# Four conditioned residual layers with gated feed-forward, LoRA and routed expert stages

A Trainium2 kernel in raw Bass, and a series of changes to it. Each change is traced through the code, then its result is given.

The kernel keeps all 2048 tokens in `x_all` and runs four residual layers over them, each in `G = 4` groups of 512 tokens. The sync engine loads tiles and stores the result, GpSimd prepares the conditioning operands and some residual additions, the tensor engine makes all matrix products, the scalar engine evaluates activations and evacuates PSUM, and the vector engine does routing, hi/lo splits and residual sums. Buffers such as `cT`, `t1`, `wT` and the eight PSUM banks are reused from group to group. Each engine has its own instruction queue, and semaphores that count finished steps per group order every hand-over between engines. Inside the vector engine, the dependent steps of the routing are ordered by the same kind of count, through `link`.

## The inputs

The reference program's inputs, by name, type and shape:

~~~text
x: float32 [64, 32, 512]
cond_128: float32 [64, 128]
fside_S_0: float32 [32]
L0_cond_W0: float32 [128, 128]
L0_cond_b0: float32 [128]
L0_cond_W1: float32 [128, 128]
L0_cond_b1: float32 [128]
L0_cond_W2: float32 [128, 8]
L0_cond_b2: float32 [8]
L0_cond_weight: float32 [8, 32, 32, 1]
L0_cond_bias_k: float32 [8, 32]
L0_ffn_W_gate: float16 [1792, 512]
L0_ffn_W_up: float16 [1792, 512]
L0_ffn_W_down: float16 [512, 1792]
L1_cond_weight: float32 [32, 8, 9]
L1_cond_c_weight: float32 [32, 128]
L1_ffn_W_base: float32 [512, 512]
L1_ffn_b_base: float32 [512]
L1_ffn_W_router: float32 [8, 512]
L1_ffn_A_stack: float32 [8, 16, 512]
L1_ffn_B_stack: float32 [8, 512, 16]
L2_cond_W0: float32 [128, 128]
L2_cond_b0: float32 [128]
L2_cond_W1: float32 [128, 128]
L2_cond_b1: float32 [128]
L2_cond_W2: float32 [128, 8]
L2_cond_b2: float32 [8]
L2_cond_weight: float32 [8, 32, 32, 1]
L2_cond_bias_k: float32 [8, 32]
L2_ffn_router_weight: float32 [64, 512]
L2_ffn_router_bias: float32 [64]
L2_ffn_expert_bias: float32 [64, 512]
L3_cond_W0: float32 [128, 128]
L3_cond_b0: float32 [128]
L3_cond_W1: float32 [128, 128]
L3_cond_b1: float32 [128]
L3_cond_W2: float32 [128, 8]
L3_cond_b2: float32 [8]
L3_cond_weight: float32 [8, 32, 32, 1]
L3_cond_bias_k: float32 [8, 32]
L3_ffn_weight: float32 [512, 512]
L3_ffn_bias: float32 [512]
L3_ffn_gate_w: float32 [8, 512]
L3_ffn_in_channel_scale: float32 [8, 512]
L3_ffn_out_channel_scale: float32 [8, 512]
~~~

## The kernel

This version passes the check below.

~~~python
from contextlib import ExitStack
import concourse.bass as bass
from concourse import mybir
F32 = mybir.dt.float32
F32R = mybir.dt.float32r
ALU = mybir.AluOpType
ACT = mybir.ActivationFunctionType
AX = mybir.AxisListType.X
P = 128
D = 512
S = D // P
ROWS = 32
NB = 64
TB = P // ROWS
NT = NB // TB
GT = 4
G = NT // GT
GB = GT * TB
TOK = GT * P
K = 8
HID = 128
FF = 1792
M = FF // P
E1, RANK, TOP1 = 8, 16, 2
LORA_SCALE = 32.0 / RANK
AR = E1 * RANK + E1
E2, TOP2 = 64, 8
E3 = 8
NPAD = 96
TAPS, PAD = 9, 4
CB = 3
ds = bass.ds
def build(nc, A, out):
    ctx = ExitStack()
    with ctx:
        def sb(name, shape, dt=F32):
            return ctx.enter_context(nc.sbuf_tensor(name, shape, dt))
        def sem(name):
            return ctx.enter_context(nc.semaphore(name))
        x_all = sb("x_all", [P, NT, D])
        xs = sb("xs", [P, GT, D])
        cT = sb("cT", [P, S, TOK])
        c_hi = sb("c_hi", [P, S, TOK], F32R)
        c_lo = sb("c_lo", [P, S, TOK], F32R)
        silu = sb("silu", [P, 2, TOK])
        hff = sb("hff", [P, 2, TOK])
        h_hi = sb("h_hi", [P, 2, TOK], F32R)
        h_lo = sb("h_lo", [P, 2, TOK], F32R)
        agg = sb("agg", [P, 3, NT, ROWS])
        prod = sb("prod", [P, GT, K, ROWS])
        wk = sb("wk", [P, 3, K, ROWS])
        kbias = sb("kbias", [P, 3, ROWS])
        kb_att = sb("kb_att", [P, 3, TB, ROWS])
        bmask = sb("bmask", [P, TB])
        tmask = sb("tmask", [P, NT])
        blk = sb("blk", [P, GT, P])
        rbias = sb("rbias", [P, GB * ROWS])
        bias_bc = sb("bias_bc", [P, TOK])
        ones = sb("ones", [P, P])
        ident = sb("ident", [P, P])
        w0 = sb("w0", [P, 3, 2 * HID + K + 2])
        b2 = sb("b2", [NB, 3 * K])
        condT = sb("condT", [P, NB])
        cwT = sb("cwT", [P, ROWS])
        fside = sb("fside", [P, ROWS])
        selrep = sb("selrep", [NB, P])
        jmask = sb("jmask", [NB, NT * K])
        h1 = sb("h1", [P, 3, NB])
        h2 = sb("h2", [P, 3, NB])
        att = sb("att", [NB, 3, K])
        att_m = sb("att_m", [NB, 3, NT * K])
        att_bc = sb("att_bc", [P, 3, NT * K])
        attT = sb("attT", [P, 3, TB])
        st0 = sb("st0", [NB, 2, 3])
        stg = sb("stg", [P, GB, P + 2])
        wconv = sb("wconv", [P, CB, P])
        scrap = sb("scrap", [P, 1])
        stat = sb("stat", [P, 4, GT])
        m8 = sb("m8", [P, GT, 8])
        t8 = sb("t8", [P, GT, 8])
        with ExitStack() as first:
            wgu = first.enter_context(nc.sbuf_tensor("wgu", [P, M, 2 * S * P], F32R))
            wdn = first.enter_context(nc.sbuf_tensor("wdn", [P, M, D], F32R))
        lg = sb("lg", [P, GT, E2])
        ex = sb("ex", [P, GT, E2])
        rest = sb("rest", [P, GT, E2])
        wbase = sb("wbase", [P, S, D])
        war = sb("war", [P, S, AR])
        wlb = sb("wlb", [P, D])
        bbase = sb("bbase", [P, D])
        hm = sb("hm", [P, GT, P])
        hmT = sb("hmT", [P, TOK])
        wr2 = sb("wr2", [P, S, NPAD])
        wr3 = sb("wr3", [P, S, NPAD])
        rb2 = sb("rb2", [P, E2])
        eb2 = sb("eb2", [P, D])
        wsg = sb("wsg", [P, S * D])
        bias3 = sb("bias3", [P, D])
        inc3 = sb("inc3", [P, D])
        outc3 = sb("outc3", [P, D])
        t1 = sb("t1", [P, GT, D])
        osc = sb("osc", [P, GT, D])
        neg = osc[:].rearrange("p j n -> p (j n)")
        wcat = sb("wcat", [P, GT, P])
        rcat = sb("rcat", [P, GT, P])
        eb_hi = sb("eb_hi", [P, D], F32R)
        eb_lo = sb("eb_lo", [P, D], F32R)
        sgn = sb("sgn", [P, S, D], F32R)
        in_hi = sb("in_hi", [P, D], F32R)
        in_lo = sb("in_lo", [P, D], F32R)
        out_hi = sb("out_hi", [P, D], F32R)
        out_lo = sb("out_lo", [P, D], F32R)
        wT = sb("wT", [P, TOK], F32R)
        ps = ctx.enter_context(nc.psum_tensor("ps", [P, 8, 512], F32))
        def bank(i):
            return ps[:, i, :]
        def acc(j):
            return bank(j)
        s_small = sem("s_small")
        s_x = sem("s_x")
        s_w0 = [sem(f"s_w0_{m}") for m in range(M)]
        s_conv = sem("s_conv")
        s_l1w = sem("s_l1w")
        s_l23w = sem("s_l23w")
        s_ones = sem("s_ones")
        s_pad = sem("s_pad")
        s_mlp = sem("s_mlp")
        s_gelu = sem("s_gelu")
        s_att = sem("s_att")
        s_aexp = sem("s_aexp")
        s_abc = sem("s_abc")
        s_abcv = sem("s_abcv")
        s_agg = [sem(f"s_agg{i}") for i in range(3)]
        s_dv = sem("s_dv")
        s_pl = sem("s_pl")
        s_xs = [sem(f"s_xs{i}") for i in range(4)]
        s_prep = [sem(f"s_prep{i}") for i in range(4)]
        s_bmm = [sem(f"s_bmm{i}") for i in range(4)]
        s_bbc = [sem(f"s_bbc{i}") for i in range(4)]
        s_cmm = [sem(f"s_cmm{i}") for i in range(4)]
        s_c = [sem(f"s_c{i}") for i in range(4)]
        s_y = [sem(f"s_y{i}") for i in range(4)]
        s_acc = [sem(f"s_acc{i}") for i in range(4)]
        s_chi, s_clo = sem("s_chi"), sem("s_clo")
        s_gate, s_up = sem("s_gate"), sem("s_up")
        s_silu, s_h, s_hhi, s_hlo = sem("s_silu"), sem("s_h"), sem("s_hhi"), sem("s_hlo")
        s_ar, s_lg1, s_ex1, s_hm = sem("s_ar"), sem("s_lg1"), sem("s_ex1"), sem("s_hm")
        s_tr1, s_hmT, s_xb1 = sem("s_tr1"), sem("s_hmT"), sem("s_xb1")
        s_r2, s_lg2, s_ex2, s_wc = sem("s_r2"), sem("s_lg2"), sem("s_ex2"), sem("s_wc")
        s_ct, s_t1, s_px = sem("s_ct"), sem("s_t1"), sem("s_px")
        s_tr2, s_wT = sem("s_tr2"), sem("s_wT")
        s_split = sem("s_split")
        s_r3, s_lg3, s_ex3, s_rc = sem("s_r3"), sem("s_lg3"), sem("s_ex3"), sem("s_rc")
        s_tr3, s_rT, s_in, s_os, s_osc = sem("s_tr3"), sem("s_rT"), sem("s_in"), sem("s_os"), sem("s_osc")
        s_xm, s_xhi, s_xlo = sem("s_xm"), sem("s_xhi"), sem("s_xlo")
        s_xb3, s_f3 = sem("s_xb3"), sem("s_f3")
        s_out = sem("s_out")
        NSMALL = 12
        block = ctx.enter_context(nc.Block())
        COND = {0: 0, 2: 1, 3: 2}
        @block.sync
        def _(sp):
            small = [(w0[:], A["mlp"]), (condT[:], A["condT"]), (b2[:], A["b2"]), (selrep[:], A["selrep"]),
                     (jmask[:], A["jmask"]), (wk[:], A["wk"]), (kbias[:], A["kbias"]), (ident[:], A["ident"]),
                     (cwT[:], A["cwT"]), (fside[:], A["fside"]), (tmask[:], A["tmask"]), (bmask[:], A["bmask"])]
            for dst, src in small:
                sp.dma_start(dst, src).then_inc(s_small, 16)
            xd = A["x"].rearrange("(j p) n -> p j n", p=P)
            sp.dma_start(xs[:], xd[:, 0:GT, :]).then_inc(s_xs[0], 16)
            sp.dma_start(x_all[:], xd).then_inc(s_x, 16)
            sp.dma_start(wconv[:], A["wconv"]).then_inc(s_conv, 16)
            with sp.Fori(1, G) as g:
                sp.wait_ge(s_cmm[0], g * S)
                sp.dma_start(xs[:], xd[:, ds(g * GT, GT), :]).then_inc(s_xs[0], 16)
            sp.wait_ge(s_up, G * M)
            for dst, src in ((war, "war"), (wbase, "wbase"), (bbase, "bbase"), (wlb, "wlb")):
                sp.dma_start(dst[:], A[src]).then_inc(s_l1w, 16)
            sp.wait_ge(s_pad, 1)
            for g in range(G):
                sp.wait_ge(s_y[0], (g + 1) * GT)
                sp.wait_ge(s_cmm[1], g * GT)
                for s in range(S):
                    for b in range(TB):
                        src = x_all[b * ROWS:(b + 1) * ROWS, ds(g * GT, GT), s * P:(s + 1) * P]
                        dst = stg[s * ROWS:(s + 1) * ROWS, b:GB:TB, 1:P + 1]
                        sp.dma_start(dst, src).then_inc(s_xs[1], 16)
            for dst, src in ((wr2[:], "wr2"), (rb2[:], "rb2"), (eb2[:], "eb2"), (wr3[:], "wr3"), (wsg[:], "wsg"),
                             (bias3[:], "bias3"), (inc3[:], "inc3"), (outc3[:], "outc3")):
                sp.dma_start(dst, A[src]).then_inc(s_l23w, 16)
            for l, last in ((2, 0), (3, 2)):
                sp.wait_ge(s_cmm[last], G * S)
                for g in range(G):
                    sp.wait_ge(s_y[l - 1], (g + 1) * GT)
                    sp.wait_ge(s_cmm[l], g * S)
                    sp.dma_start(xs[:], x_all[:, ds(g * GT, GT), :]).then_inc(s_xs[l], 16)
            od = out.rearrange("(j p) n -> p j n", p=P)
            with sp.Fori(0, G) as g:
                sp.wait_ge(s_y[3], (g + 1) * GT)
                sp.dma_start(od[:, ds(g * GT, GT), :], x_all[:, ds(g * GT, GT), :]).then_inc(s_out, 16)
            sp.wait_ge(s_out, 16 * G)
        @block.gpsimd
        def _(pool):
            pool.memset(ones[:], 1.0).then_inc(s_ones, 1)
            pool.memset(stg[:, :, 0:P + 2:P + 1], 0.0).then_inc(s_pad, 1)
            for m in range(M):
                pool.dma_start(wgu[:, m, :], A["wgu"][m]).then_inc(s_w0[m], 16)
                pool.dma_start(wdn[:, m, :], A["wdn"][m]).then_inc(s_w0[m], 16)
            chain = [0]
            def step(ins):
                chain[0] += 1
                ins.then_inc(s_pl, 1)
                pool.wait_ge(s_pl, chain[0])
            def mix(i, q):
                a = att_bc[:, i, q * GT * K:(q + 1) * GT * K].rearrange("p (j k) -> p j k", k=K)
                step(pool.tensor_tensor(prod[:], a.unsqueeze(3).broadcast_to([P, GT, K, ROWS]),
                                        wk[:, i].unsqueeze(1).broadcast_to([P, GT, K, ROWS]), ALU.mult))
                for n in (4, 2):
                    step(pool.tensor_tensor(prod[:, :, 0:n], prod[:, :, 0:n], prod[:, :, n:2 * n], ALU.add))
                pool.tensor_tensor(agg[:, i, q * GT:(q + 1) * GT], prod[:, :, 0], prod[:, :, 1],
                                   ALU.add).then_inc(s_agg[i], 1)
                pool.wait_ge(s_agg[i], q + 1)
            def prepare(l, g):
                if l == 1:
                    pool.wait_ge(s_cmm[0], G * S)
                    pool.wait_ge(s_bmm[1], g)
                    pool.tensor_tensor(rbias[:].rearrange("p (b o) -> p b o", o=ROWS),
                                       condT[:, ds(g * GB, GB)].unsqueeze(2).broadcast_to([P, GB, ROWS]),
                                       cwT[:].unsqueeze(1).broadcast_to([P, GB, ROWS]),
                                       ALU.mult).then_inc(s_prep[1], 1)
                    return
                i = COND[l]
                pool.wait_ge(s_bmm[l], g)
                pool.tensor_tensor(rbias[:].rearrange("p (j n) -> p j n", j=GT),
                                   kb_att[:, i].rearrange("p b o -> p (b o)").unsqueeze(1).broadcast_to([P, GT, P]),
                                   tmask[:, ds(g * GT, GT)].unsqueeze(2).broadcast_to([P, GT, P]),
                                   ALU.mult).then_inc(s_prep[l], 1)
                pool.wait_ge(s_cmm[l], g * S)
                pool.tensor_tensor(blk[:].rearrange("p j (b o) -> p j b o", b=TB),
                                   agg[:, i, ds(g * GT, GT)].unsqueeze(2).broadcast_to([P, GT, TB, ROWS]),
                                   bmask[:].unsqueeze(1).unsqueeze(3).broadcast_to([P, GT, TB, ROWS]),
                                   ALU.mult).then_inc(s_prep[l], 1)
            pool.wait_ge(s_small, 16 * NSMALL)
            pool.wait_ge(s_ones, 1)
            pool.wait_ge(s_abcv, 6)
            for i in range(3):
                ins = pool.tensor_tensor(kb_att[:, i], kbias[:, i].unsqueeze(1).broadcast_to([P, TB, ROWS]),
                                         attT[:, i].unsqueeze(2).broadcast_to([P, TB, ROWS]), ALU.mult)
            step(ins)
            mix(0, 0)
            prepare(0, 0)
            for q in range(1, G):
                mix(0, q)
            with pool.Fori(1, G) as g:
                prepare(0, g)
            for i in (1, 2):
                for q in range(G):
                    mix(i, q)
            prepare(1, 0)
            def base_bias(g):
                pool.wait_ge(s_l1w, 64)
                pool.wait_ge(s_xs[1], 256 * (g + 1))
                xg = x_all[:, ds(g * GT, GT), :]
                pool.tensor_tensor(xg, xg, bbase[:].unsqueeze(1).broadcast_to([P, GT, D]),
                                   ALU.add).then_inc(s_xb1, 1)
            with pool.Fori(1, G) as g:
                base_bias(g - 1)
                prepare(1, g)
            base_bias(G - 1)
            pool.wait_ge(s_bmm[1], G)
            prepare(2, 0)
            def add_scaled(g):
                for j in range(GT):
                    pool.wait_ge(s_t1, g * GT + j + 1)
                    pool.wait_ge(s_xs[2], (g + 1) * 16)
                    xg = x_all[:, ds(g * GT + j, 1), :]
                    pool.tensor_tensor(xg, xg, t1[:, j:j + 1, :], ALU.add).then_inc(s_px, 1)
            with pool.Fori(1, G) as g:
                prepare(2, g)
                add_scaled(g - 1)
            add_scaled(G - 1)
            prepare(3, 0)
            def bias_3(g):
                pool.wait_ge(s_xs[3], 16 * (g + 1))
                xg = x_all[:, ds(g * GT, GT), :]
                pool.tensor_tensor(xg, xg, bias3[:].unsqueeze(1).broadcast_to([P, GT, D]), ALU.add).then_inc(s_xb3, 1)
            def finish_3(g):
                for j in range(GT):
                    pool.wait_ge(s_f3, g * GT + j + 1)
                    xg = x_all[:, ds(g * GT + j, 1), :]
                    pool.tensor_tensor(xg, xg, t1[:, j:j + 1, :], ALU.add).then_inc(s_y[3], 1)
            bias_3(0)
            prepare(3, 1)
            with pool.Fori(1, G - 1) as g:
                bias_3(g)
                pool.wait_ge(s_xb3, g)
                finish_3(g - 1)
                prepare(3, g + 1)
            bias_3(G - 1)
            pool.wait_ge(s_xb3, G - 1)
            finish_3(G - 2)
            pool.wait_ge(s_xb3, G)
            finish_3(G - 1)
        @block.tensor
        def _(pe):
            def mm(o, l, r, start=True, stop=True):
                return pe.matmul(o, l, r, start=start, stop=stop)
            pe.wait_ge(s_small, 16 * NSMALL)
            for i in range(3):
                mm(bank(0)[:, i * NB:(i + 1) * NB], w0[:, i, 0:HID], condT[:]).then_inc(s_mlp, 1)
            for i in range(3):
                pe.wait_ge(s_gelu, i + 1)
                mm(bank(1)[:, i * NB:(i + 1) * NB], w0[:, i, HID:2 * HID], h1[:, i]).then_inc(s_mlp, 1)
            for i in range(3):
                pe.wait_ge(s_gelu, 4 + i)
                mm(bank(2)[0:NB, i * K:(i + 1) * K], h2[:, i], w0[:, i, 2 * HID:2 * HID + K]).then_inc(s_mlp, 1)
            for i in range(3):
                pe.wait_ge(s_att, 7 + i)
                mm(bank(3)[:, i * NT * K:(i + 1) * NT * K], selrep[:], att_m[:, i]).then_inc(s_abc, 1)
                mm(bank(4)[:, i * TB:(i + 1) * TB], att_m[:, i], selrep[:, 0:P:ROWS]).then_inc(s_abc, 1)
            def cond(l, g, banks, before):
                pe.wait_ge(s_prep[l], 2 * g + 1)
                before[0]()
                mm(bank(banks[0]), ones[:], rbias[:]).then_inc(s_bmm[l], 1)
                pe.wait_ge(s_xs[l], 16 * (g + 1))
                pe.wait_ge(s_prep[l], 2 * g + 2)
                for s in range(S):
                    before[1 + s]()
                    for j in range(GT):
                        ins = mm(bank(banks[1 + s])[:, j * P:(j + 1) * P], xs[:, j, s * P:(s + 1) * P], blk[:, j])
                    ins.then_inc(s_cmm[l], 1)
            def nothing():
                pass
            def gate_up(g, m):
                n = g * M + m
                if m == 0:
                    pe.wait_ge(s_clo, S * (g + 1))
                else:
                    pe.wait_ge(s_w0[m], 32)
                if m >= 2:
                    pe.wait_ge(s_h, n - 1)
                b = 4 + 2 * (m % 2)
                for u, done in ((0, s_gate), (1, s_up)):
                    for s in range(S):
                        w = wgu[:, m, (u * S + s) * P:(u * S + s + 1) * P]
                        for c in (c_hi, c_lo):
                            ins = mm(bank(b + u), w, c[:, s], start=s == 0 and c is c_hi, stop=s == S - 1 and c is c_lo)
                    ins.then_inc(done, 1)
            def down(g, m):
                pe.wait_ge(s_hlo, g * M + m + 1)
                if m == 0:
                    pe.wait_ge(s_y[0], g * GT)
                for j in range(GT):
                    cols = slice(j * P, (j + 1) * P)
                    mm(acc(j), h_hi[:, m % 2, cols], wdn[:, m], start=m == 0, stop=False)
                    ins = mm(acc(j), h_lo[:, m % 2, cols], wdn[:, m], start=False, stop=m == M - 1)
                    if m == M - 1:
                        ins.then_inc(s_acc[0], 1)
            def layer0(g, more):
                for m in range(M):
                    gate_up(g, m)
                    if m >= 1:
                        down(g, m - 1)
                if more:
                    cond(0, g + 1, [5, 4, 5, 6, 7],
                         [lambda: pe.wait_ge(s_h, g * M + M - 1), nothing,
                          lambda: pe.wait_ge(s_bbc[0], g + 2),
                          lambda: pe.wait_ge(s_h, g * M + M), nothing])
                down(g, M - 1)
            pe.wait_ge(s_ones, 1)
            pe.wait_ge(s_abcv, 6)
            cond(0, 0, [5, 4, 5, 6, 7], [nothing, nothing, lambda: pe.wait_ge(s_bbc[0], 1), nothing, nothing])
            pe.wait_ge(s_w0[0], 32)
            with pe.Fori(0, G - 1) as g:
                layer0(g, True)
            layer0(G - 1, False)
            def conv_bias(g, first):
                pe.wait_ge(s_prep[1], g + 1)
                pe.wait_ge(s_hm, g)
                mm(bank(7), ones[:], rbias[:]).then_inc(s_bmm[1], 1)
            def conv(g, j):
                if j == 0:
                    pe.wait_ge(s_xs[1], 256 * (g + 1))
                if j == GT - 1:
                    pe.wait_ge(s_bbc[1], g + 1)
                for b in range(TB):
                    for c in range(CB):
                        ins = mm(bank(4 + j)[:, b * P:(b + 1) * P], stg[:, j * TB + b, c:c + P], wconv[:, c],
                                 start=c == 0, stop=c == CB - 1)
                ins.then_inc(s_cmm[1], 1)
            def lora_a_router(g):
                pe.wait_ge(s_l1w, 64)
                for j in range(GT):
                    pe.wait_ge(s_c[1], GT * g + GT)
                    for s in range(S):
                        ins = mm(bank(4 + j)[:, 0:AR], cT[:, s, j * P:(j + 1) * P], war[:, s], s == 0, s == S - 1)
                ins.then_inc(s_ar, 1)
            def base(g):
                pe.wait_ge(s_y[1], GT * g)
                for j in range(GT):
                    for s in range(S):
                        mm(acc(j), cT[:, s, j * P:(j + 1) * P], wbase[:, s], s == 0, False)
            def turn_hm(g):
                for j in range(GT):
                    ins = pe.transpose(bank(4)[:, j * P:(j + 1) * P], hm[:, j], ident[:])
                ins.then_inc(s_tr1, 1)
            def lora_b(g):
                pe.wait_ge(s_hmT, g + 1)
                for j in range(GT):
                    mm(acc(j), hmT[:, j * P:(j + 1) * P], wlb[:], False, True).then_inc(s_acc[1], 1)
            pe.wait_ge(s_conv, 16)
            pe.wait_ge(s_pad, 1)
            pe.wait_ge(s_h, G * M)
            pe.wait_ge(s_y[0], G * GT)
            conv_bias(0, True)
            for j in range(GT):
                conv(0, j)
            def layer1(g, more):
                lora_a_router(g)
                base(g)
                if more:
                    conv_bias(g + 1, False)
                    for j in range(GT - 1):
                        conv(g + 1, j)
                    pe.wait_ge(s_c[1], GT * (g + 1) + 1)
                else:
                    pe.wait_ge(s_hm, g + 1)
                turn_hm(g)
                if more:
                    conv(g + 1, GT - 1)
                lora_b(g)
            with pe.Fori(0, G - 1) as g:
                layer1(g, True)
            layer1(G - 1, False)
            def cond2(g):
                cond(2, g, [5, 6, 7, 5, 4],
                     [nothing, nothing, nothing, lambda: pe.wait_ge(s_bbc[2], g + 1), lambda: pe.wait_ge(s_lg2, g)])
            def router2(g):
                pe.wait_ge(s_c[2], S * (g + 1))
                pe.wait_ge(s_y[2], GT * g)
                for j in range(GT):
                    for s in range(S):
                        ins = mm(bank(4)[:, j * P:j * P + NPAD], cT[:, s, j * P:(j + 1) * P], wr2[:, s], s == 0, s == S - 1)
                ins.then_inc(s_r2, 1)
            def turn_c(g):
                pe.wait_ge(s_t1, GT * g)
                for j in range(GT):
                    for s in range(S):
                        ins = pe.transpose(acc(j)[:, s * P:(s + 1) * P], cT[:, s, j * P:(j + 1) * P], ident[:])
                    ins.then_inc(s_ct, 1)
            MIX = [5, 7, 4, 6]
            def layer2(g, more):
                router2(g)
                turn_c(g)
                if more:
                    cond2(g + 1)
                pe.wait_ge(s_wc, g + 1)
                if more:
                    pe.wait_ge(s_c[2], S * (g + 2))
                for j in range(GT):
                    ins = pe.transpose(bank(6)[:, j * P:(j + 1) * P], wcat[:, j], ident[:])
                ins.then_inc(s_tr2, 1)
                pe.wait_ge(s_wT, g + 1)
                for j in range(GT):
                    mm(bank(MIX[j]), wT[:, j * P:(j + 1) * P], eb_hi[:], True, False)
                    mm(bank(MIX[j]), wT[:, j * P:(j + 1) * P], eb_lo[:], False, True).then_inc(s_acc[2], 1)
            cond2(0)
            pe.wait_ge(s_l23w, 16 * 8)
            pe.wait_ge(s_y[1], G * GT)
            pe.wait_ge(s_split, 4)
            with pe.Fori(0, G - 1) as g:
                layer2(g, True)
            layer2(G - 1, False)
            def cond3(g):
                pe.wait_ge(s_xm, S * g)
                cond(3, g, [5, 4, 5, 6, 7], [nothing, nothing, lambda: pe.wait_ge(s_bbc[3], g + 1), nothing, nothing])
            def router3(g):
                pe.wait_ge(s_c[3], S * (g + 1))
                for j in range(GT):
                    for s in range(S):
                        ins = mm(bank(4)[:, j * P:j * P + NPAD], cT[:, s, j * P:(j + 1) * P], wr3[:, s], s == 0, s == S - 1)
                ins.then_inc(s_r3, 1)
            def sign_product(g):
                pe.wait_ge(s_xlo, S * (g + 1))
                for j in range(GT):
                    pe.wait_ge(s_osc, GT * g + j + 1)
                    for s in range(S):
                        cols = slice(j * P, (j + 1) * P)
                        mm(acc(j), c_hi[:, s, cols], sgn[:, s], s == 0, False)
                        ins = mm(acc(j), c_lo[:, s, cols], sgn[:, s], False, s == S - 1)
                    ins.then_inc(s_acc[3], 1)
            def scales(g):
                pe.wait_ge(s_rc, g + 1)
                for j in range(GT):
                    ins = pe.transpose(bank(5)[:, j * P:(j + 1) * P], rcat[:, j], ident[:])
                ins.then_inc(s_tr3, 1)
                pe.wait_ge(s_rT, g + 1)
                for s in range(S):
                    mm(bank(4 + s), in_hi[:, s * P:(s + 1) * P], wT[:]).then_inc(s_in, 1)
                for j in range(GT):
                    pe.wait_ge(s_f3, GT * (g - 1) + j + 1) if not (isinstance(g, int) and g == 0) else None
                    mm(acc(j), wT[:, j * P:(j + 1) * P], out_hi[:]).then_inc(s_os, 1)
            pe.wait_ge(s_y[2], G * GT)
            pe.wait_ge(s_split, 8)
            cond3(0)
            router3(0)
            scales(0)
            cond3(1)
            with pe.Fori(1, G - 1) as g:
                router3(g)
                sign_product(g - 1)
                scales(g)
                cond3(g + 1)
            router3(G - 1)
            sign_product(G - 2)
            scales(G - 1)
            sign_product(G - 1)
        @block.scalar
        def _(act):
            act.wait_ge(s_small, 16 * NSMALL)
            for n, (src, dst) in enumerate(((bank(0), h1), (bank(1), h2))):
                act.wait_ge(s_mlp, 3 * n + 3)
                for i in range(3):
                    b = w0[:, i, 2 * HID + K + n:2 * HID + K + n + 1]
                    act.activation(dst[:, i], src[:, i * NB:(i + 1) * NB], ACT.Gelu, bias=b).then_inc(s_gelu, 1)
            act.wait_ge(s_att, 3)
            act.activation(att[:], att[:], ACT.Exp).then_inc(s_aexp, 1)
            act.wait_ge(s_abc, 6)
            for i in range(3):
                act.activation(att_bc[:, i], bank(3)[:, i * NT * K:(i + 1) * NT * K], ACT.Copy).then_inc(s_abcv, 1)
                act.activation(attT[:, i], bank(4)[:, i * TB:(i + 1) * TB], ACT.Copy).then_inc(s_abcv, 1)
            def bias(l, g, b):
                act.wait_ge(s_bmm[l], g + 1)
                act.wait_ge(s_c[l], g * S)
                act.activation(bias_bc[:], bank(b), ACT.Copy).then_inc(s_bbc[l], 1)
            def split_c(g):
                for s in range(S):
                    act.wait_ge(s_c[0], S * g + s + 1)
                    act.activation(c_hi[:, s], cT[:, s], ACT.Copy).then_inc(s_chi, 1)
            def layer0(g, more):
                for m in range(M):
                    n = g * M + m
                    act.wait_ge(s_gate, n + 1)
                    act.activation(silu[:, m % 2], bank(4 + 2 * (m % 2)), ACT.Silu).then_inc(s_silu, 1)
                    act.wait_ge(s_h, n + 1)
                    act.activation(h_hi[:, m % 2], hff[:, m % 2], ACT.Copy).then_inc(s_hhi, 1)
                if more:
                    bias(0, g + 1, 5)
                    split_c(g + 1)
            bias(0, 0, 5)
            split_c(0)
            with act.Fori(0, G - 1) as g:
                layer0(g, True)
            layer0(G - 1, False)
            def exp(s_in, s_done, g, width):
                act.wait_ge(s_in, g + 1)
                act.activation(ex[:, :, 0:width], lg[:, :, 0:width], ACT.Exp).then_inc(s_done, 1)
            def layer1(g):
                exp(s_lg1, s_ex1, g, E1)
                act.wait_ge(s_tr1, g + 1)
                act.activation(hmT[:], bank(4), ACT.Copy).then_inc(s_hmT, 1)
            with act.Fori(0, G) as g:
                layer1(g)
            act.wait_ge(s_c[1], G * GT)
            bias(2, 0, 5)
            def layer2(g, more):
                exp(s_lg2, s_ex2, g, E2)
                if more:
                    bias(2, g + 1, 5)
                act.wait_ge(s_wc, g + 1)
                act.wait_ge(s_px, GT * g)
                for j in range(GT):
                    act.wait_ge(s_ct, GT * g + j + 1)
                    act.activation(t1[:, j], acc(j), ACT.Copy, scale=stat[:, 3, j:j + 1]).then_inc(s_t1, 1)
                act.wait_ge(s_tr2, g + 1)
                act.activation(wT[:], bank(6), ACT.Copy).then_inc(s_wT, 1)
            with act.Fori(0, G - 1) as g:
                layer2(g, True)
            layer2(G - 1, False)
            def scales(g):
                exp(s_lg3, s_ex3, g, E3)
                act.wait_ge(s_tr3, g + 1)
                act.activation(wT[:], bank(5), ACT.Copy).then_inc(s_rT, 1)
                for s in range(S):
                    act.wait_ge(s_xm, S * g + s + 1)
                    act.activation(c_hi[:, s], cT[:, s], ACT.Copy).then_inc(s_xhi, 1)
                for j in range(GT):
                    act.wait_ge(s_os, GT * g + j + 1)
                    act.activation(osc[:, j], acc(j), ACT.Copy).then_inc(s_osc, 1)
            act.wait_ge(s_acc[2], G * GT)
            bias(3, 0, 5)
            scales(0)
            bias(3, 1, 5)
            with act.Fori(1, G - 1) as g:
                scales(g)
                bias(3, g + 1, 5)
            scales(G - 1)
        @block.vector
        def _(dve):
            def tt(o, a, b, op):
                return dve.tensor_tensor(o, a, b, op)
            flat = att[:].rearrange("b i k -> b (i k)")
            dve.wait_ge(s_small, 16 * NSMALL)
            dve.wait_ge(s_mlp, 9)
            tt(flat, bank(2)[0:NB, 0:3 * K], b2[:], ALU.add).then_inc(s_att, 1)
            dve.wait_ge(s_att, 1)
            dve.tensor_reduce(st0[:, 0], att[:], AX, ALU.max).then_inc(s_att, 1)
            dve.wait_ge(s_att, 2)
            tt(att[:], att[:], st0[:, 0].unsqueeze(2).broadcast_to([NB, 3, K]), ALU.subtract).then_inc(s_att, 1)
            dve.wait_ge(s_aexp, 1)
            dve.tensor_reduce(st0[:, 0], att[:], AX, ALU.add).then_inc(s_att, 1)
            dve.wait_ge(s_att, 4)
            dve.reciprocal(st0[:, 1], st0[:, 0]).then_inc(s_att, 1)
            dve.wait_ge(s_att, 5)
            tt(att[:], att[:], st0[:, 1].unsqueeze(2).broadcast_to([NB, 3, K]), ALU.mult).then_inc(s_att, 1)
            dve.wait_ge(s_att, 6)
            for i in range(3):
                tt(att_m[:, i].rearrange("b (j k) -> b j k", k=K), jmask[:].rearrange("b (j k) -> b j k", k=K),
                   att[:, i].unsqueeze(1).broadcast_to([NB, NT, K]), ALU.mult).then_inc(s_att, 1)
            def cond(l, g, banks, split=None):
                dve.wait_ge(s_bbc[l], g + 1)
                for s in range(S + 1):
                    if s < S:
                        dve.wait_ge(s_cmm[l], S * g + s + 1)
                        tt(cT[:, s], bank(banks[s]), bias_bc[:], ALU.add).then_inc(s_c[l], 1)
                    if split and s >= 1:
                        split(g, s - 1)
            def split_c(g, s):
                dve.wait_ge(s_chi, S * g + s + 1)
                tt(c_lo[:, s], cT[:, s], c_hi[:, s].bitcast(F32), ALU.subtract).then_inc(s_clo, 1)
            def layer0(g, more):
                for m in range(M):
                    n = g * M + m
                    dve.wait_ge(s_silu, n + 1)
                    dve.wait_ge(s_up, n + 1)
                    tt(hff[:, m % 2], silu[:, m % 2], bank(5 + 2 * (m % 2)), ALU.mult).then_inc(s_h, 1)
                    dve.wait_ge(s_hhi, n + 1)
                    tt(h_lo[:, m % 2], hff[:, m % 2], h_hi[:, m % 2].bitcast(F32), ALU.subtract).then_inc(s_hlo, 1)
                if more:
                    cond(0, g + 1, [4, 5, 6, 7], split_c)
                for j in range(GT):
                    dve.wait_ge(s_acc[0], g * GT + j + 1)
                    xt = x_all[:, ds(g * GT + j, 1), :]
                    tt(xt, xt, acc(j).unsqueeze(1), ALU.add).then_inc(s_y[0], 1)
            cond(0, 0, [4, 5, 6, 7], split_c)
            dve.wait_ge(s_x, 16)
            with dve.Fori(0, G - 1) as g:
                layer0(g, True)
            layer0(G - 1, False)
            dn = [0]
            def cond1(g):
                dve.wait_ge(s_bmm[1], g + 1)
                v = bias_bc[:].rearrange("p (b o) -> p b o", o=ROWS)
                tt(v, bank(7).rearrange("p (b o) -> p b o", o=ROWS),
                   fside[:].unsqueeze(1).broadcast_to([P, GB, ROWS]), ALU.add).then_inc(s_bbc[1], 1)
                dve.wait_ge(s_bbc[1], g + 1)
                for j in range(GT):
                    dve.wait_ge(s_cmm[1], GT * g + j + 1)
                    o = cT[:, :, j * P:(j + 1) * P].rearrange("p s (b o) -> p b s o", o=ROWS)
                    tt(o, bank(4 + j).rearrange("p (b s o) -> p b s o", b=TB, s=S),
                       v[:, j * TB:(j + 1) * TB].unsqueeze(2).broadcast_to([P, TB, S, ROWS]), ALU.add).then_inc(s_c[1], 1)
            def bc(v, n):
                return v.unsqueeze(2).broadcast_to([P, GT, n])
            def alone():
                dve.memset(scrap[:], 0.0)
            def softmax_head(src, width, g, s_done, s_exp, first, link):
                link(dve.tensor_reduce(stat[:, 0], src, AX, ALU.max))
                tt(lg[:, :, 0:width], src, bc(stat[:, 0], width), ALU.subtract).then_inc(s_done, 1)
                dve.wait_ge(s_exp, g + 1)
                alone()
            def linker(s, base, per, g):
                n = [0]
                def link(ins, apart=False):
                    n[0] += 1
                    ins.then_inc(s, 1)
                    dve.wait_ge(s, base + per * g + n[0])
                    if apart:
                        alone()
                link.count = n
                return link
            PER1 = 9
            def route1(g):
                link = linker(s_dv, 0, PER1, g)
                dve.wait_ge(s_ar, g + 1)
                head = ps[:, 4:8, E1 * RANK:AR]
                softmax_head(head, E1, g, s_lg1, s_ex1, False, link)
                e = ex[:, :, 0:E1]
                for j in range(GT):
                    ins = dve.max(m8[:, j], ex[:, j, 0:E1])
                link(ins)
                link(dve.tensor_copy(t8[:, :, 0:TOP1], m8[:, :, 0:TOP1]), True)
                for j in range(GT):
                    ins = dve.match_replace(rest[:, j, 0:E1], t8[:, j], ex[:, j, 0:E1], 0.0)
                link(ins)
                link(tt(stat[:, 1], m8[:, :, 0], m8[:, :, 1], ALU.add))
                link(tt(lg[:, :, 0:E1], e, rest[:, :, 0:E1], ALU.subtract))
                link(dve.reciprocal(stat[:, 2], stat[:, 1]))
                link(dve.tensor_scalar(stat[:, 2], stat[:, 2], LORA_SCALE, None, ALU.mult))
                link(tt(lg[:, :, 0:E1], lg[:, :, 0:E1], bc(stat[:, 2], E1), ALU.mult))
                assert link.count[0] == PER1
                h = ps[:, 4:8, 0:E1 * RANK].rearrange("p j (e r) -> p j e r", r=RANK)
                tt(hm[:].rearrange("p j (e r) -> p j e r", r=RANK), h,
                   lg[:, :, 0:E1].unsqueeze(3).broadcast_to([P, GT, E1, RANK]), ALU.mult).then_inc(s_hm, 1)
            dve.memset(t8[:], -1.0).then_inc(s_pad, 1)
            dve.wait_ge(s_pad, 2)
            cond1(0)
            def residual(l, g, src):
                for j in range(GT):
                    dve.wait_ge(s_acc[l], GT * g + j + 1)
                    xt = x_all[:, ds(g * GT + j, 1), :]
                    tt(xt, xt, bank(src[j]).unsqueeze(1), ALU.add).then_inc(s_y[l], 1)
            with dve.Fori(0, G - 1) as g:
                route1(g)
                cond1(g + 1)
                dve.wait_ge(s_xb1, g + 1)
                residual(1, g, range(GT))
            route1(G - 1)
            dve.wait_ge(s_xb1, G)
            residual(1, G - 1, range(GT))
            dve.wait_ge(s_l23w, 16 * 8)
            dve.tensor_copy(eb_hi[:], eb2[:]).then_inc(s_split, 1)
            dve.tensor_copy(out_lo[:], outc3[:]).then_inc(s_split, 1)
            dve.tensor_copy(in_lo[:], inc3[:]).then_inc(s_split, 1)
            dve.wait_ge(s_split, 3)
            tt(eb_lo[:], eb2[:], eb_hi[:].bitcast(F32), ALU.subtract).then_inc(s_split, 1)
            cond(2, 0, [6, 7, 5, 4])
            PER2 = 9
            base2 = PER1 * G
            def route2(g):
                link = linker(s_dv, base2, PER2, g)
                dve.wait_ge(s_r2, g + 1)
                lt = bank(4).rearrange("p (j e) -> p j e", j=GT)[:, :, 0:E2]
                link(tt(lg[:], lt, rb2[:].unsqueeze(1).broadcast_to([P, GT, E2]), ALU.add))
                link(dve.tensor_reduce(stat[:, 0], lg[:], AX, ALU.max))
                tt(lg[:], lg[:], bc(stat[:, 0], E2), ALU.subtract).then_inc(s_lg2, 1)
                dve.wait_ge(s_ex2, g + 1)
                link(dve.tensor_reduce(stat[:, 1], ex[:], AX, ALU.add))
                link(dve.reciprocal(stat[:, 2], stat[:, 1]))
                link(tt(ex[:], ex[:], bc(stat[:, 2], E2), ALU.mult), True)
                for j in range(GT):
                    ins = dve.max(m8[:, j], ex[:, j])
                link(ins, True)
                for j in range(GT):
                    ins = dve.match_replace(rest[:, j], m8[:, j], ex[:, j], 0.0)
                link(ins)
                dve.wait_ge(s_t1, GT * g)
                dve.tensor_reduce(stat[:, 3], m8[:], AX, ALU.add)
                link(tt(lg[:], ex[:], rest[:], ALU.subtract))
                link(dve.tensor_copy(wcat[:, :, 0:E2].bitcast(F32R), lg[:]))
                tt(wcat[:, :, E2:2 * E2], lg[:], wcat[:, :, 0:E2], ALU.subtract).then_inc(s_wc, 1)
                assert link.count[0] == PER2
            MIX = [5, 7, 4, 6]
            def final2(g):
                for j in range(GT):
                    dve.wait_ge(s_acc[2], GT * g + j + 1)
                    dve.wait_ge(s_px, GT * g + j + 1)
                    xt = x_all[:, ds(g * GT + j, 1), :]
                    tt(xt, xt, bank(MIX[j]).unsqueeze(1), ALU.add).then_inc(s_y[2], 1)
            with dve.Fori(0, G - 1) as g:
                route2(g)
                cond(2, g + 1, [6, 7, 5, 4])
                final2(g)
            route2(G - 1)
            half = P // 2
            tt(in_hi[half:P], inc3[half:P], in_lo[half:P].bitcast(F32), ALU.subtract).then_inc(s_split, 1)
            tt(out_hi[half:P], outc3[half:P], out_lo[half:P].bitcast(F32), ALU.subtract).then_inc(s_split, 1)
            dve.tensor_copy(in_hi[0:half], inc3[0:half])
            dve.tensor_copy(out_hi[0:half], outc3[0:half]).then_inc(s_split, 1)
            link = linker(s_dv, base2 + PER2 * G, 1, 0)
            link(dve.tensor_scalar(neg, wsg[:], 0.0, None, ALU.is_lt))
            dve.scalar_tensor_tensor(sgn[:].rearrange("p s n -> p (s n)"), wsg[:], 0.0, neg, ALU.is_gt,
                                     ALU.subtract).then_inc(s_split, 1)
            final2(G - 1)
            dve.memset(rcat[:], 0.0)
            PER3 = 6
            base3 = base2 + PER2 * G + 1
            def route3(g):
                link = linker(s_dv, base3, PER3, g)
                dve.wait_ge(s_r3, g + 1)
                lt = bank(4).rearrange("p (j e) -> p j e", j=GT)[:, :, 0:E3]
                softmax_head(lt, E3, g, s_lg3, s_ex3, False, link)
                e = ex[:, :, 0:E3]
                link(dve.tensor_reduce(stat[:, 1], e, AX, ALU.add))
                link(dve.reciprocal(stat[:, 2], stat[:, 1]))
                link(tt(e, e, bc(stat[:, 2], E3), ALU.mult))
                r4 = rcat[:].rearrange("p j (q k) -> p j q k", q=4)
                for q in (0, 2):
                    ins = dve.tensor_copy(r4[:, :, q, 0:E3].bitcast(F32R), e)
                link(ins)
                link(tt(r4[:, :, 1, 0:E3], e, r4[:, :, 0, 0:E3], ALU.subtract))
                assert link.count[0] == PER3
                tt(r4[:, :, 3, 0:E3], e, r4[:, :, 0, 0:E3], ALU.subtract).then_inc(s_rc, 1)
            def scale_in(g):
                for s in range(S + 1):
                    if s < S:
                        dve.wait_ge(s_in, S * g + s + 1)
                        tt(cT[:, s], cT[:, s], bank(4 + s), ALU.mult).then_inc(s_xm, 1)
                    if s >= 1:
                        dve.wait_ge(s_xhi, S * g + s)
                        tt(c_lo[:, s - 1], cT[:, s - 1], c_hi[:, s - 1].bitcast(F32), ALU.subtract).then_inc(s_xlo, 1)
            def scale_out(g):
                dve.wait_ge(s_y[3], GT * g)
                for j in range(GT):
                    dve.wait_ge(s_acc[3], GT * g + j + 1)
                    tt(t1[:, j], osc[:, j], acc(j), ALU.mult).then_inc(s_f3, 1)
            cond(3, 0, [4, 5, 6, 7])
            route3(0)
            scale_in(0)
            dve.wait_ge(s_xlo, S)
            cond(3, 1, [4, 5, 6, 7])
            with dve.Fori(1, G - 1) as g:
                route3(g)
                scale_out(g - 1)
                scale_in(g)
                dve.wait_ge(s_xlo, S * (g + 1))
                cond(3, g + 1, [4, 5, 6, 7])
            route3(G - 1)
            scale_out(G - 2)
            scale_in(G - 1)
            scale_out(G - 1)
def kernel(**inputs):
    import numpy as np
    import concourse.bacc as bacc
    from concourse.bass_utils import run_bass_kernel_spmd as launch
    v = {n: np.asarray(a) for n, a in inputs.items()}
    def cols(a):
        return a.reshape(*a.shape[:-1], P, S).swapaxes(-1, -2).reshape(a.shape)
    def rows(a):
        return a.reshape(P, S, a.shape[-1])
    def everywhere(a):
        return np.broadcast_to(a, (P, *a.shape))
    conds = ("L0_cond_", "L2_cond_", "L3_cond_")
    def padded(a, n):
        o = np.zeros((*a.shape[:-1], n), a.dtype)
        o[..., :a.shape[-1]] = a
        return o
    mlp = np.stack([np.concatenate([v[c + "W0"], v[c + "W1"], v[c + "W2"], v[c + "b0"][:, None],
                                    v[c + "b1"][:, None]], 1) for c in conds], 1)
    b2 = np.broadcast_to(np.concatenate([v[c + "b2"] for c in conds]), (NB, 3 * K))
    wk = np.stack([np.tile(v[c + "weight"][..., 0].transpose(2, 0, 1), (TB, 1, 1)) for c in conds], 1)
    kbias = np.stack([np.tile(v[c + "bias_k"], (NT, 1)) for c in conds], 1)
    tmask = np.repeat(np.eye(NT, dtype=np.float32), K, 0)
    selrep = np.zeros((NB, TB, ROWS), np.float32)
    selrep[np.arange(NB), np.arange(NB) % TB] = 1
    jmask = np.zeros((NB, NT, K), np.float32)
    jmask[np.arange(NB), np.arange(NB) // TB] = 1
    cw = v["L1_cond_weight"]
    wconv = np.zeros((S, ROWS, CB, S, ROWS), np.float32)
    ig = cw.shape[1]
    for r in range(S):
        for tap in range(TAPS):
            at = r + tap - PAD + S
            for o in range(ROWS):
                i0 = o // ig * ig
                wconv[at % S, i0:i0 + ig, at // S, r, o] = cw[o, :, tap]
    def four(a):
        o = np.zeros((4, P // 4, a.shape[1]), a.dtype)
        o[:, :a.shape[0]] = a
        return o.reshape(P, -1)
    gu = np.stack([v["L0_ffn_W_gate"], v["L0_ffn_W_up"]])
    gu = gu.reshape(2, M, P, P, S).transpose(1, 3, 0, 4, 2).reshape(M, P, 2 * S * P)
    dn = cols(np.ascontiguousarray(v["L0_ffn_W_down"].T)).reshape(M, P, D)
    a_r = np.concatenate([v["L1_ffn_A_stack"].reshape(E1 * RANK, D), v["L1_ffn_W_router"]])
    host = {
        "x": cols(v["x"].reshape(NB * ROWS, D)),
        "mlp": mlp, "condT": v["cond_128"].T, "b2": b2, "selrep": selrep.reshape(NB, P),
        "jmask": jmask.reshape(NB, NT * K), "wk": wk, "kbias": kbias, "tmask": tmask, "bmask": np.repeat(np.eye(TB, dtype=np.float32), ROWS, 0),
        "ident": np.eye(P, dtype=np.float32), "cwT": v["L1_cond_c_weight"].T, "fside": everywhere(v["fside_S_0"]),
        "bbase": everywhere(cols(v["L1_ffn_b_base"])), "wgu": gu, "wdn": dn,
        "wconv": wconv.reshape(P, CB, P), "wbase": cols(rows(v["L1_ffn_W_base"].T)), "war": rows(a_r.T),
        "wlb": cols(v["L1_ffn_B_stack"].transpose(0, 2, 1).reshape(E1 * RANK, D)),
        "wr2": padded(rows(v["L2_ffn_router_weight"].T), NPAD), "rb2": everywhere(v["L2_ffn_router_bias"]),
        "eb2": np.tile(cols(v["L2_ffn_expert_bias"]), (2, 1)),
        "wr3": padded(rows(v["L3_ffn_gate_w"].T), NPAD),
        "wsg": cols(rows(v["L3_ffn_weight"].T)).reshape(P, S * D), "bias3": everywhere(cols(v["L3_ffn_bias"])),
        "inc3": four(cols(v["L3_ffn_in_channel_scale"])), "outc3": four(cols(v["L3_ffn_out_channel_scale"])),
    }
    nc = bacc.Bacc("TRN2", target_bir_lowering=False, num_devices=1)
    arrays, aps = {}, {}
    for name, a in host.items():
        a = np.ascontiguousarray(a)
        arrays["in_" + name] = a
        aps[name] = nc.dram_tensor("in_" + name, a.shape, mybir.dt.from_np(a.dtype), kind="ExternalInput").ap()
    out = nc.dram_tensor("out_x", (NB * ROWS, D), F32, kind="ExternalOutput").ap()
    build(nc, aps, out)
    r = launch(nc, [arrays], core_ids=[0])
    y = np.asarray(r.results[0]["out_x"])
    return np.ascontiguousarray(y.reshape(NB * ROWS, S, P).swapaxes(-1, -2)).reshape(NB, ROWS, D)
~~~

## The check

Each version is built for the chip and then run in the instruction-level simulator with its race detector on. The run must end, and the outputs must be finite and agree with the reference within bounds. A version can fail by a data race (a PSUM bank conflict among them), a semaphore race, a deadlock, NaN or inf, wrong values, a read of memory that it has not written, or a refusal by the build. The simulator fills memory that was never written with NaN and refuses most reads of bytes that still belong to an earlier tile.

## Change 1, to the kernel above

~~~diff
--- before.py
+++ after.py
@@ -805,13 +805,11 @@
             cond(3, 0, [4, 5, 6, 7])
             route3(0)
             scale_in(0)
-            dve.wait_ge(s_xlo, S)
             cond(3, 1, [4, 5, 6, 7])
             with dve.Fori(1, G - 1) as g:
                 route3(g)
                 scale_out(g - 1)
                 scale_in(g)
-                dve.wait_ge(s_xlo, S * (g + 1))
                 cond(3, g + 1, [4, 5, 6, 7])
             route3(G - 1)
             scale_out(G - 2)
~~~

The change removes the two vector-engine waits on `s_xlo` that stood between `scale_in` and the following `cond(3, ...)`. Two things are to be checked: whether every read of `cT` by the `c_hi` copies and the `c_lo` subtractions is over before `cond` overwrites that slice, and whether `sign_product` still reads `c_hi` and `c_lo` only after `scale_in` has finished them.

`scale_in` queues product 0, product 1, subtraction 0, product 2, subtraction 1, product 3, subtraction 2, subtraction 3. Each subtraction waits for `s_xhi`, so all four `c_hi` copies have read `cT` before `cond` begins. For the subtractions, `cond` itself waits only for `s_bbc[l]` and `s_cmm[l]`. The matmuls behind `s_cmm[3]` follow `pe.wait_ge(s_xm, S * g)`, which in `cond3(1)` is count 4, raised by product 3. That covers subtractions 0 and 1, queued ahead of product 3. Subtraction 2 is queued behind it, so its read of `cT[:, 2]` has no semaphore order before the add of `cond(3, 1, ...)` that writes `cT[:, 2]`.

Three vector instructions lie between the two in a FIFO queue, so harm on the chip is unlikely; the rule broken is that of the race detector.

`sign_product` keeps `pe.wait_ge(s_xlo, S * (g + 1))`, and each `s_xlo` step comes from a subtraction that waited for its `c_hi`. That place holds, and the unordered write of `cT[:, 2]` remains.

Verdict: it fails with a data race.

Result: the version failed with a data race.

~~~text
RaceCondition: Single-core race (core 0)
WRITE(cT) without proper synchronization with prior op READ(cT) which is DVE instruction #426, but this WRITE is only synchronized with DVE instructions through #425.
Prior Instruction I-3295 : DVE TensorTensor wait:S[s_xhi]>=3 out=[dt.float32r@c_lo_set+1024:[[2048, 128], [1, 512]]] in=[dt.float32@cT_set+1024:[[2048, 128], [1, 512]], dt.float32@c_hi_set+1024:[[2048, 128], [1, 512]]] op=AluOpType.subtract  update:S[s_xlo]++1
Current Instruction I-3304 : DVE TensorTensor wait:S[s_cmm3]>=7 out=[dt.float32@cT_set+1024:[[2048, 128], [1, 512]]] in=[dt.float32@ps_set+3072:[[4096, 128], [1, 512]], dt.float32@bias_bc_set:[[512, 128], [1, 512]]] op=AluOpType.add  update:S[s_c3]++1
~~~

## Change 2, to the kernel above

~~~diff
--- before.py
+++ after.py
@@ -467,6 +467,7 @@
             pe.wait_ge(s_l23w, 16 * 8)
             pe.wait_ge(s_y[1], G * GT)
             pe.wait_ge(s_split, 4)
+            router2(0)
             with pe.Fori(0, G - 1) as g:
                 layer2(g, True)
             layer2(G - 1, False)
@@ -567,7 +568,6 @@
                 if more:
                     bias(2, g + 1, 5)
                 act.wait_ge(s_wc, g + 1)
-                act.wait_ge(s_px, GT * g)
                 for j in range(GT):
                     act.wait_ge(s_ct, GT * g + j + 1)
                     act.activation(t1[:, j], acc(j), ACT.Copy, scale=stat[:, 3, j:j + 1]).then_inc(s_t1, 1)
~~~

The change adds a call of `router2(0)` ahead of the tensor engine's `layer2` loop and removes the scalar engine's wait on `s_px` before the `t1` copies. Two things are to be checked: whether each count of `s_r2` that `route2` awaits means that `bank(4)` holds that group's finished logits, and whether `add_scaled` has read `t1` before the next group's copies overwrite it.

`layer2(g, more)` begins with `router2(g)`, so group 0's logits are now computed twice. The first call raises `s_r2` to 1. The second waits for `s_c[2]` at 4 and `s_y[2]` at 0, both already reached, and sends sixteen more matmuls to `bank(4)`. `route2(0)` waits for `s_r2` at 1 and then reads `bank(4)` through `lt` to add `rb2`. Count 1 covers the first call only, so the second call's writes and this read are unordered. The Trainium skill (PSUM — Partial Sum Buffer) makes two engines on one bank and quadrant at once an error, with mostly wrong data for the reader.

The `t1` copies of group `g` wait for `s_wc` at `g + 1`. That step comes from the last subtraction of `route2(g)`, queued behind `final2(g - 1)`, which waited for `s_px` up to `4 * g`. All of `add_scaled(g - 1)` has therefore read `t1`, and this place holds. The conflict on `bank(4)` in group 0 stands.

Verdict: it fails with a data race.

Result: the version failed with a data race.

~~~text
PsumBankConflict: PSUM bank conflict (core 0): DVE READ(ps) and the earlier PE WRITE(ps) both use PSUM bank 4, partitions 0-31, and nothing orders them: the earlier instruction is PE instruction #1818 and engine DVE is only synchronized with PE instructions through #1816. Two engines may not access one 2048-byte PSUM bank within the same 32-partition quadrant at the same time, reads included and whether or not their bytes overlap (here partitions 0-127 on PE and 0-127 on DVE): the bank is one single-ported RAM per partition and the hardware does not arbitrate. On trn2 the NEFF runs to completion and NRT reports TRAINIUM_NC_ERROR_TYPE_PSUM_COLLISION (NRT_EXEC_COMPLETED_WITH_ERR, code 1004), a colliding read can return corrupted data and a colliding Activation or DVE write is mostly dropped; measured for every pairing of a PE write, an Activation read or write and a DVE read or write in one block, clean across quadrants and across banks. Order the two with a semaphore wait, or put them on different banks. (neuron-cc's scheduler fences such pairs, in a pass concourse does not run; Tile serializes the accesses to each PSUM bank.)
[cut]
~~~

## Change 3, to the kernel above

~~~diff
--- before.py
+++ after.py
@@ -395,7 +395,6 @@
                         ins = mm(bank(4 + j)[:, 0:AR], cT[:, s, j * P:(j + 1) * P], war[:, s], s == 0, s == S - 1)
                 ins.then_inc(s_ar, 1)
             def base(g):
-                pe.wait_ge(s_y[1], GT * g)
                 for j in range(GT):
                     for s in range(S):
                         mm(acc(j), cT[:, s, j * P:(j + 1) * P], wbase[:, s], s == 0, False)
@@ -415,7 +414,6 @@
             for j in range(GT):
                 conv(0, j)
             def layer1(g, more):
-                lora_a_router(g)
                 base(g)
                 if more:
                     conv_bias(g + 1, False)
@@ -428,6 +426,10 @@
                 if more:
                     conv(g + 1, GT - 1)
                 lora_b(g)
+                if more:
+                    lora_a_router(g + 1)
+                    pe.wait_ge(s_y[1], GT * (g + 1))
+            lora_a_router(0)
             with pe.Fori(0, G - 1) as g:
                 layer1(g, True)
             layer1(G - 1, False)
@@ -436,20 +438,17 @@
                      [nothing, nothing, nothing, lambda: pe.wait_ge(s_bbc[2], g + 1), lambda: pe.wait_ge(s_lg2, g)])
             def router2(g):
                 pe.wait_ge(s_c[2], S * (g + 1))
-                pe.wait_ge(s_y[2], GT * g)
                 for j in range(GT):
                     for s in range(S):
                         ins = mm(bank(4)[:, j * P:j * P + NPAD], cT[:, s, j * P:(j + 1) * P], wr2[:, s], s == 0, s == S - 1)
                 ins.then_inc(s_r2, 1)
             def turn_c(g):
-                pe.wait_ge(s_t1, GT * g)
                 for j in range(GT):
                     for s in range(S):
                         ins = pe.transpose(acc(j)[:, s * P:(s + 1) * P], cT[:, s, j * P:(j + 1) * P], ident[:])
                     ins.then_inc(s_ct, 1)
-            MIX = [5, 7, 4, 6]
+            MIX = [4, 5, 7, 6]
             def layer2(g, more):
-                router2(g)
                 turn_c(g)
                 if more:
                     cond2(g + 1)
@@ -463,10 +462,16 @@
                 for j in range(GT):
                     mm(bank(MIX[j]), wT[:, j * P:(j + 1) * P], eb_hi[:], True, False)
                     mm(bank(MIX[j]), wT[:, j * P:(j + 1) * P], eb_lo[:], False, True).then_inc(s_acc[2], 1)
+                if more:
+                    pe.wait_ge(s_y[2], GT * g + 1)
+                    router2(g + 1)
+                    pe.wait_ge(s_y[2], GT * (g + 1))
+                    pe.wait_ge(s_t1, GT * (g + 1))
             cond2(0)
             pe.wait_ge(s_l23w, 16 * 8)
             pe.wait_ge(s_y[1], G * GT)
             pe.wait_ge(s_split, 4)
+            router2(0)
             with pe.Fori(0, G - 1) as g:
                 layer2(g, True)
             layer2(G - 1, False)
@@ -567,12 +572,13 @@
                 if more:
                     bias(2, g + 1, 5)
                 act.wait_ge(s_wc, g + 1)
-                act.wait_ge(s_px, GT * g)
                 for j in range(GT):
                     act.wait_ge(s_ct, GT * g + j + 1)
                     act.activation(t1[:, j], acc(j), ACT.Copy, scale=stat[:, 3, j:j + 1]).then_inc(s_t1, 1)
                 act.wait_ge(s_tr2, g + 1)
                 act.activation(wT[:], bank(6), ACT.Copy).then_inc(s_wT, 1)
+                if more:
+                    act.wait_ge(s_px, GT * (g + 1))
             with act.Fori(0, G - 1) as g:
                 layer2(g, True)
             layer2(G - 1, False)
@@ -742,13 +748,12 @@
                 for j in range(GT):
                     ins = dve.match_replace(rest[:, j], m8[:, j], ex[:, j], 0.0)
                 link(ins)
-                dve.wait_ge(s_t1, GT * g)
                 dve.tensor_reduce(stat[:, 3], m8[:], AX, ALU.add)
                 link(tt(lg[:], ex[:], rest[:], ALU.subtract))
                 link(dve.tensor_copy(wcat[:, :, 0:E2].bitcast(F32R), lg[:]))
                 tt(wcat[:, :, E2:2 * E2], lg[:], wcat[:, :, 0:E2], ALU.subtract).then_inc(s_wc, 1)
                 assert link.count[0] == PER2
-            MIX = [5, 7, 4, 6]
+            MIX = [4, 5, 7, 6]
             def final2(g):
                 for j in range(GT):
                     dve.wait_ge(s_acc[2], GT * g + j + 1)
@@ -798,7 +803,6 @@
                         dve.wait_ge(s_xhi, S * g + s)
                         tt(c_lo[:, s - 1], cT[:, s - 1], c_hi[:, s - 1].bitcast(F32), ALU.subtract).then_inc(s_xlo, 1)
             def scale_out(g):
-                dve.wait_ge(s_y[3], GT * g)
                 for j in range(GT):
                     dve.wait_ge(s_acc[3], GT * g + j + 1)
                     tt(t1[:, j], osc[:, j], acc(j), ALU.mult).then_inc(s_f3, 1)
@@ -813,9 +817,11 @@
                 scale_in(g)
                 dve.wait_ge(s_xlo, S * (g + 1))
                 cond(3, g + 1, [4, 5, 6, 7])
+                dve.wait_ge(s_y[3], GT * g)
             route3(G - 1)
             scale_out(G - 2)
             scale_in(G - 1)
+            dve.wait_ge(s_y[3], GT * (G - 1))
             scale_out(G - 1)
 def kernel(**inputs):
     import numpy as np
~~~

The change moves `lora_a_router`, `router2` and several waits to the ends of preceding iterations, reorders `MIX` on both engines, and drops an `s_t1` wait from `route2`. Two things are to be checked: whether `bank(4)` has been read by `final2` before `router2(g + 1)` writes it, and whether the `t1` copies have read `stat[:, 3]` before `route2` writes it again.

Both `MIX` lists are `[4, 5, 7, 6]`. `final2(g)` reads `bank(4)` at `j = 0` and raises `s_y[2]` to `4 * g + 1`; the tensor engine waits for exactly that count before `router2(g + 1)`. The read is over when the new logits are written. `router2(0)` and the three calls at iteration ends give `s_r2` one step per group, and their `s_c[2]` waits also cover the reads of `cT` in `turn_c`.

`stat[:, 3]` is read by the four `t1` copies, each raising `s_t1`. `add_scaled(g - 1)` awaits each of those steps before it raises `s_px`, and `final2(g - 1)` awaits `s_px` up to `4 * g`. `route2(g)` is queued behind that `final2`, so group `g - 1` has finished with `stat[:, 3]`.

The moved waits still stand ahead of their users: `s_t1` at `4 * (g + 1)` before `turn_c(g + 1)`, `s_y[1]` at `4 * (g + 1)` before `base(g + 1)`, `s_y[2]` at `4 * (g + 1)` before `cond2(g + 2)`, `s_px` at `4 * (g + 1)` before the `t1` copies of group `g + 1`, `s_y[3]` at `4 * g` before `scale_out(g)`. Each counts work of groups already issued.

Verdict: it passes the check.

Result: the version passed the check.

## Change 4, on top of change 3

~~~diff
--- before.py
+++ after.py
@@ -347,8 +347,6 @@
                     ins.then_inc(done, 1)
             def down(g, m):
                 pe.wait_ge(s_hlo, g * M + m + 1)
-                if m == 0:
-                    pe.wait_ge(s_y[0], g * GT)
                 for j in range(GT):
                     cols = slice(j * P, (j + 1) * P)
                     mm(acc(j), h_hi[:, m % 2, cols], wdn[:, m], start=m == 0, stop=False)
~~~

The change removes the wait on `s_y[0]` that `down` made at `m == 0` before the first matmul into each `acc(j)`. Two things are to be checked: whether the awaited `s_hlo` count implies that the vector engine has read every `acc(j)` of the previous group, and whether the last group's `acc(j)` reads are over before `base` in layer 1 writes those banks.

Group `g - 1` ends in the vector queue with four adds that read `acc(0)` to `acc(3)`. Group `g` follows with the product into `hff` and the subtraction into `h_lo` for `m = 0`. `s_hlo` gains 14 steps per group, so it stands at `14 * g` until that subtraction completes, and `pe.wait_ge(s_hlo, g * M + m + 1)` passes only then. The subtraction waits for `s_hhi`, whose scalar copy waited for `s_h`, the completed `hff` product. The Trainium skill (PSUM — Partial Sum Buffer) gives VectorE a strict FIFO queue, so the four reads lie before that product. In group 0 the wait removed was for count 0, and banks 0 to 3 are released by the time `pe.wait_ge(s_abcv, 6)` passes.

After `layer0(G - 1, False)` the tensor engine passes `pe.wait_ge(s_y[0], G * GT)`, count 16, ahead of `conv_bias(0, True)`. Each group gives four steps, so 16 includes the last group's four reads. `base(0)` is issued behind that line and writes free banks.

Verdict: it passes the check.

Result: the version passed the check.

## Change 5, on top of change 4

~~~diff
--- before.py
+++ after.py
@@ -469,7 +469,6 @@
             pe.wait_ge(s_l23w, 16 * 8)
             pe.wait_ge(s_y[1], G * GT)
             pe.wait_ge(s_split, 4)
-            router2(0)
             with pe.Fori(0, G - 1) as g:
                 layer2(g, True)
             layer2(G - 1, False)
@@ -570,6 +569,7 @@
                 if more:
                     bias(2, g + 1, 5)
                 act.wait_ge(s_wc, g + 1)
+                act.wait_ge(s_px, GT * g)
                 for j in range(GT):
                     act.wait_ge(s_ct, GT * g + j + 1)
                     act.activation(t1[:, j], acc(j), ACT.Copy, scale=stat[:, 3, j:j + 1]).then_inc(s_t1, 1)
~~~

The change removes the `router2(0)` call ahead of the tensor engine's `layer2` loop and adds a scalar-engine wait on `s_px` before the `t1` copies. Two things are to be checked: whether the `s_px` count awaited for group `g` is reached without depending on that group's `t1`, and whether `s_r2` reaches every count that `route2` awaits, from the first group on.

The new wait in group `g` is for `s_px` at `4 * g`. `add_scaled(0)` to `add_scaled(g - 1)` raise it that far, from `s_t1` steps of earlier iterations, and for group 0 the count is 0. Group `g`'s own copies are not needed, so this place holds.

`router2` is now called only as `router2(g + 1)` at the end of `layer2(g, True)`, three times in all. The first call stands behind `pe.wait_ge(s_wc, g + 1)`; `s_wc` reaches 1 in `route2(0)`, which waits for `s_r2` at 1. That is a circle.

Ahead of that wait, `layer2(0, True)` opens with `turn_c(0)`, which transposes from `cT[:, 0]`. Between `cond2(0)` and this read stand waits for `s_l23w`, `s_y[1]` and `s_split` at 4. Step 4 of `s_split` is the `eb_lo` subtraction, queued just before `cond(2, 0, [6, 7, 5, 4])`, whose first add writes `cT[:, 0]` and signals `s_c[2]`. The transpose and that write are unordered, and this race is met before the circle closes.

Verdict: it fails with a data race.

Result: the version failed with a data race.

~~~text
RaceCondition: Single-core race (core 0)
READ(cT) without proper synchronization with prior op WRITE(cT) which is DVE instruction #287, but this READ is only synchronized with DVE instructions through #286.
Prior Instruction I-3046 : DVE TensorTensor wait:S[s_cmm2]>=1 out=[dt.float32@cT_set:[[2048, 128], [1, 512]]] in=[dt.float32@ps_set+3072:[[4096, 128], [1, 512]], dt.float32@bias_bc_set:[[512, 128], [1, 512]]] op=AluOpType.add  update:S[s_c2]++1
Current Instruction I-1756 :  PE Matmult out=[dt.float32@ps_set:[[4096, 128], [1, 128]]] in=[dt.float32@ident_set:[[128, 128], [1, 128]], dt.float32@cT_set:[[2048, 128], [1, 128]]] start_tensor_calc=True stop_tensor_calc=True is_transpose=True tile_size=(128, 128) tile_position=(0, 0) 
~~~

## Change 6, on top of change 4

~~~diff
--- before.py
+++ after.py
@@ -575,8 +575,6 @@
                     act.activation(t1[:, j], acc(j), ACT.Copy, scale=stat[:, 3, j:j + 1]).then_inc(s_t1, 1)
                 act.wait_ge(s_tr2, g + 1)
                 act.activation(wT[:], bank(6), ACT.Copy).then_inc(s_wT, 1)
-                if more:
-                    act.wait_ge(s_px, GT * (g + 1))
             with act.Fori(0, G - 1) as g:
                 layer2(g, True)
             layer2(G - 1, False)
@@ -746,6 +744,7 @@
                 for j in range(GT):
                     ins = dve.match_replace(rest[:, j], m8[:, j], ex[:, j], 0.0)
                 link(ins)
+                dve.wait_ge(s_t1, GT * g)
                 dve.tensor_reduce(stat[:, 3], m8[:], AX, ALU.add)
                 link(tt(lg[:], ex[:], rest[:], ALU.subtract))
                 link(dve.tensor_copy(wcat[:, :, 0:E2].bitcast(F32R), lg[:]))
~~~

The change removes the `s_px` wait at the end of the scalar engine's `layer2` and adds an `s_t1` wait before `route2` writes `stat[:, 3]`. Two things are to be checked: whether `add_scaled` has read each `t1` slice before the next group's copy overwrites it, and whether the `s_t1` count awaited in `route2` is reached without depending on that same `route2`.

The copies into `t1` for group `g` follow `act.wait_ge(s_wc, g + 1)`. That step is raised by the last subtraction of `route2(g)`. In the vector queue `final2(g - 1)` comes before `route2(g)`, and it waits for `s_px` at `4 * (g - 1) + j + 1` for each `j`, ending at `4 * g`. `add_scaled(g - 1)` raises those four steps as its adds complete, so every `t1` slice has been read. For `g = 1` this is `s_px` at 4 ahead of `s_wc` at 2. No copy of the next group can start sooner.

The wait added in `route2(g)` is for `s_t1` at `4 * g`. Those steps come from groups 0 to `g - 1`: the copies of group `g - 1` need `s_wc` at `g`, from `route2(g - 1)`, and `s_ct` up to `4 * g`, from `turn_c(g - 1)`. Neither needs `route2(g)`. In group 0 the count is 0, and later it is already reached, because `add_scaled(g - 1)` awaited `s_t1` before raising the `s_px` that `final2(g - 1)` required.

Verdict: it passes the check.

Result: the version passed the check.

## Change 7, on top of change 4

~~~diff
--- before.py
+++ after.py
@@ -815,11 +815,9 @@
                 scale_in(g)
                 dve.wait_ge(s_xlo, S * (g + 1))
                 cond(3, g + 1, [4, 5, 6, 7])
-                dve.wait_ge(s_y[3], GT * g)
             route3(G - 1)
             scale_out(G - 2)
             scale_in(G - 1)
-            dve.wait_ge(s_y[3], GT * (G - 1))
             scale_out(G - 1)
 def kernel(**inputs):
     import numpy as np
~~~

The change removes the vector engine's two waits on `s_y[3]`, one at the end of the layer 3 loop body and one before `scale_out(G - 1)`. Two things are to be checked: whether `finish_3(g - 1)` has read `t1` before `scale_out(g)` overwrites it for the groups up to `G - 2`, and whether `finish_3(G - 2)` has read `t1` before `scale_out(G - 1)` overwrites it.

For groups 1 to `G - 2`, `scale_out(g)` is queued behind `cond(3, g + 1, [4, 5, 6, 7])`. That `cond` waits for `s_cmm[3]`, whose matmuls waited for `s_prep[3]` from `prepare(3, g + 1)`. GpSimd issues that `prepare` after `finish_3(g - 1)`. The Trainium skill (GPSIMD Engine Reference) has each core start an instruction only when its share of the one before is finished, and completion needs all eight cores. The reads of `t1` are over, so this place holds.

For group 3, GpSimd issues `bias_3(G - 1)` and then `finish_3(G - 2)`, with no `prepare` behind it. The vector engine runs `scale_out(2)`, raising `s_f3` to 12, then `scale_in(3)` and `scale_out(3)`. Their waits are `s_in` and `s_acc[3]` from the tensor engine and `s_xhi` from the scalar engine, which follow `s_f3`, `s_xlo`, `s_osc` and the like, none raised by `finish_3(2)`. At `s_acc[3]` 13 the vector engine overwrites `t1[:, 0]` while GpSimd's `j = 0` add of `finish_3(2)` may still be reading it.

Verdict: it fails with a data race.

Result: the version failed with a data race.

~~~text
RaceCondition: Single-core race (core 0)
WRITE(t1) without proper synchronization with prior op READ(t1) which is Pool instruction #147, but this WRITE is only synchronized with Pool instructions through #145.
Prior Instruction I-609 :  PL TensorTensor wait:S[s_f3]>=9 out=[dt.float32@x_all_set+4096:[[8192, 128], [1, 512]]] in=[dt.float32@x_all_set+4096:[[8192, 128], [1, 512]], dt.float32@t1_set:[[2048, 128], [1, 512]]] op=AluOpType.add  update:S[s_y3]++1
Current Instruction I-3451 : DVE TensorTensor wait:S[s_acc3]>=13 out=[dt.float32@t1_set:[[2048, 128], [1, 512]]] in=[dt.float32@osc_set:[[2048, 128], [1, 512]], dt.float32@ps_set:[[4096, 128], [1, 512]]] op=AluOpType.mult  update:S[s_f3]++1
~~~
